# A change to a kernel

A Trainium2 kernel in Tile. Each change is traced through the code before it is run; then its result is given, and at the end why.

## The inputs

The reference program's inputs, by name, type and shape:

~~~text
L0_attn_x: float32 [8, 1024, 256]
L0_attn_w_qkva: float32 [768, 256]
L0_attn_gamma: float32 [256]
L0_ffn_router_w: float32 [256, 8]
L0_ffn_w0_kernel: float32 [8, 256, 1368]
L0_ffn_w1_kernel: float32 [8, 256, 1368]
L0_ffn_wo_kernel: float32 [8, 1368, 256]
~~~

## The kernel

This version passes the check below. Parts that the changes do not touch are left out, as marked.

~~~python
from contextlib import ExitStack
import concourse.bass as bass
import concourse.tile as tile
from concourse import mybir
from concourse.masks import make_identity, make_upper_triangular
from concourse._compat import with_exitstack
FP = mybir.dt.float32
I32 = mybir.dt.int32
BF = mybir.dt.bfloat16
AF = mybir.ActivationFunctionType
ALU = mybir.AluOpType
AX = mybir.AxisListType
@with_exitstack
def kernel_body(
    ctx: ExitStack,
    tc: tile.TileContext,
    x: bass.AP,
    w_qkva: bass.AP,
    gamma: bass.AP,
    router_w: bass.AP,
    w0: bass.AP,
    w1: bass.AP,
    wo: bass.AP,
    out: bass.AP,
):
    nc = tc.nc
    P = 128
    B, N, D = x.shape
    NE, _, H = w0.shape
    KC = D // P
    G, S = B, N
    CAP = (int(2.0 * S / NE) + 3) // 4 * 4
    NH = CAP // P
    U = 512
    UT = U // P
    UPG = S // U
    TPG = S // P
    NC_H = -(-H // P)
    HS = [min(P, H - c * P) for c in range(NC_H)]
    HF = H // P
    EPS = 1e-5
    GB = 2
    NB = G // GB
    T = GB * TPG
    UB = GB * UPG
    NS = -(-NC_H // 2)
    FRONT = UB + 2
    SQ = 32
    SW = [min(2 * P, H - s * 2 * P) for s in range(NS)]
    const = ctx.enter_context(tc.tile_pool(name="const", bufs=1))
    wpool = ctx.enter_context(tc.tile_pool(name="weights", bufs=5))
    pa = ctx.enter_context(tc.tile_pool(name="tokens", bufs=1))
    pg = ctx.enter_context(tc.tile_pool(name="gate", bufs=1))
    route = ctx.enter_context(tc.tile_pool(name="route", bufs=2))
    pb = ctx.enter_context(tc.tile_pool(name="experts", bufs=2))
    dram = ctx.enter_context(tc.tile_pool(name="dram", bufs=1, space=bass.MemoryType.DRAM))
    psum = ctx.enter_context(tc.tile_pool(name="psum", bufs=1, space=bass.MemoryType.PSUM))
    def bank(tag, name):
        return psum.tile([P, 512], FP, tag=tag, name=name, bufs=1)
    side = ["aside"]
    def ps_a(name):
        if len(side) > 1:
            side.append(side.pop(0))
        return bank(side[-1], name)
    picked = [None]
    def ps(name):
        return bank(picked[0], name) if picked[0] else ps_a(name)
    gam = const.tile([P, KC], FP, tag="gam", name="gam")
    nc.scalar.dma_start(gam, gamma.rearrange("(c p) -> p c", p=P))
    CT = 32
    wr = const.tile([P, KC, CT], FP, tag="wr", name="wr")
    nc.gpsimd.memset(wr, 0.0)
    nc.scalar.dma_start(wr[:, :, :NE], router_w.rearrange("(c p) e -> p c e", p=P))
    wq_sb = [pb.tile([P, 3, D], FP, tag="xc", name=f"wq_{i}", bufs=2) for i in range(2)]
    def load_x(u):
        b, hf = divmod(u, UPG)
        t = pa.tile([P, UT, D], FP, tag="xt", name=f"xt{u}", bufs=4)
        nc.sync.dma_start(t, x[b, hf * U : (hf + 1) * U, :].rearrange("(i p) d -> p i d", p=P))
        return t
    def load_w(b, e, s):
        lo, w = s * 2 * P, SW[s]
        a = wpool.tile([P, 2, KC, 2 * P], FP, tag="w01", name=f"w01_{b}_{e}_{s}", bufs=5)
        nc.sync.dma_start(a[:, 0, :, :w], w0[e, :, lo : lo + w].rearrange("(k p) h -> p k h", p=P))
        nc.sync.dma_start(a[:, 1, :, :w], w1[e, :, lo : lo + w].rearrange("(k p) h -> p k h", p=P))
        return a
    def load_wo(b, e, s):
        lo, w = s * 2 * P, SW[s]
        o = wpool.tile([P, 2, D], FP, tag="wo", name=f"wo_{b}_{e}_{s}")
        if w == 2 * P:
            nc.sync.dma_start(o, wo[e, lo : lo + w, :].rearrange("(c p) d -> p c d", p=P))
        else:
            nc.sync.dma_start(o[:w, 0, :], wo[e, lo : lo + w, :])
        return o
# ... lines 94 to 101 left out
    ident = const.tile([P, P], FP, tag="ident", name="ident")
    make_identity(nc, ident)
    before = const.tile([P, P], FP, tag="before", name="before")
    make_upper_triangular(nc, before, val=1.0, diag=False)
    nc.gpsimd.tensor_scalar(before, before, -1.0, None, ALU.add)
    ones = const.tile([P, P], FP, tag="ones", name="ones")
    nc.gpsimd.memset(ones, 1.0)
    slots = const.tile([P, CAP], BF, tag="slots", name="slots")
    nc.gpsimd.iota(slots, pattern=[[1, CAP]], base=0, channel_multiplier=0,
                   allow_small_or_imprecise_dtypes=True)
    desc = const.tile([P, NE], FP, tag="desc", name="desc")
    nc.gpsimd.iota(desc, pattern=[[-1, NE]], base=NE, channel_multiplier=0,
                   allow_small_or_imprecise_dtypes=True)
    rows = const.tile([P, 2, TPG], FP, tag="rows", name="rows")
# ... lines 116 to 119 left out
    on = const.tile([P, 2 * GB * NE * TPG], FP, tag="on", name="on")
    nc.gpsimd.memset(on, 1.0)
    nc.gpsimd.memset(on.rearrange("p (n j) -> p n j", j=TPG)[:, :, 0], 0.0)
    digits = const.tile([P, NE], FP, tag="digits", name="digits")
# ... lines 124 to 133 left out
    power = const.tile([P, 2, UT], FP, tag="power", name="power")
    nc.gpsimd.memset(power, -0.5)
    class Step:
        def __init__(self, key, parts, needs=(), weight=0, banks=0, lag=0.2, rank=0, then=()):
            self.key, self.parts, self.lag, self.rank = key, list(parts), lag, rank
            self.needs = [needs, *then]
            self.weight, self.banks, self.at, self.end = weight, banks, 0, 0.0
            self.far = None, 0
        def __call__(self):
            while self.at < len(self.parts):
                self.at += 1
                self.parts[self.at - 1][2]()
        @property
        def done(self):
            return self.at == len(self.parts)
    wT = const.tile([P, KC, 3 * D], FP, tag="wT", name="wT")
    def weight_step(k, half):
        at = {}
        def turn():
            at["pw"] = ps(f"pw_{k}_{half}")
            for c in range(3):
                nc.tensor.transpose(
                    at["pw"][:, c * P : (c + 1) * P], wq_sb[half][:, c, k * P : (k + 1) * P], ident,
                )
        def scale():
            nc.scalar.activation(
                wT[:, k, half * 3 * P : (half + 1) * 3 * P], at["pw"][:, : 3 * P],
                AF.Copy, scale=gam[:, k : k + 1],
            )
        return Step(("W", k, half), [("PE", 0.4, turn), ("ACT", 0.58, scale)], banks=1, rank=-1)
    xn_d = [dram.tile([S, D], FP, tag=f"xn{g}", name=f"xn{g}") for g in range(G)]
    y_d = [dram.tile([NE * CAP, D], FP, tag=f"y{g}", name=f"y{g}") for g in range(G)]
    x1_d = [dram.tile([U, D], FP, tag=f"x1{u}", name=f"x1{u}") for u in range(G * UPG)]
    logits, gates, yrow, tok = {}, {}, {}, {}
    def moments(t, src, nm, half):
        if half == 0:
            t["st"] = pa.tile([P, UT, 6], FP, tag="bst", name=f"bst_{nm}", bufs=3)
            t["mv"] = pa.tile([P, UT, 2], FP, tag="bmv", name=f"bmv_{nm}", bufs=8)
        for i in range(half * UT // 2, (half + 1) * UT // 2):
            nc.vector.bn_stats(t["st"][:, i, :], src[:, i, :])
            nc.vector.bn_aggr(t["mv"][:, i, :], t["st"][:, i, :])
    def roots(t, nm):
        k = 2 if nm[0] == "a" else 1
        r = t["r"] = pa.tile([P, k, UT], FP, tag=f"r{k}", name=f"r_{nm}", bufs=4)
        nc.gpsimd.tensor_scalar(r[:, 0, :], t["mv"][:, :, 1], EPS, None, ALU.add)
        if k == 2:
            nc.gpsimd.tensor_scalar(r[:, 1, :], t["mv"][:, :, 1], 1e-37, None, ALU.max)
        nc.gpsimd.tensor_tensor(r, r, power[:, :k, :], ALU.pow)
    def scale_rows(dst, src, mv, rs, half):
        for i in range(half * UT // 2, (half + 1) * UT // 2):
            nc.vector.tensor_scalar(
                dst[:, i, :], src[:, i, :], mv[:, i, 0:1], rs[:, i : i + 1],
                ALU.subtract, ALU.mult,
            )
    def to_channels(pt, src, k):
        for i in range(UT):
            nc.tensor.transpose(
                pt[:, i * P : (i + 1) * P], src[:, i, k * P : (k + 1) * P], ident
            )
    alone = [True]
    carry, last_choice = {}, {}
    def unit_steps(u):
# ... lines 196 to 198 left out
        def load():
            if u + 1 < G * UPG and u + 1 not in xts:
                xts[u + 1] = load_x(u + 1)
        def first_norm():
            r, mv = t["r"], t["mv"]
            sc = t["sc"] = pa.tile([P, UT], FP, tag="sc", name=f"sc_{u}", bufs=4)
            nc.vector.scalar_tensor_tensor(
                sc, r[:, 0, :], 1e12 * float(D) ** 0.5, r[:, 1, :], ALU.mult, ALU.min
            )
            t["h"] = pa.tile([P, UT, D], FP, tag="h", name=f"h_{u}")
            if alone[0]:
                t["off"] = pa.tile([P, UT], FP, tag="off", name=f"off_{u}", bufs=4)
                nc.vector.scalar_tensor_tensor(
                    t["off"], mv[:, :, 0], -1.0, sc, ALU.mult, ALU.mult
                )
        def first_rows(half):
            if "off" not in t:
                scale_rows(t["h"], xts[u], t["mv"], t["sc"], half)
                return
            for i in range(half * UT // 2, (half + 1) * UT // 2):
                nc.scalar.activation(
                    t["h"][:, i, :], xts[u][:, i, :], AF.Identity,
                    bias=t["off"][:, i : i + 1], scale=t["sc"][:, i : i + 1],
                )
        def h_channels(k):
            if "hT" not in t:
                t["hT"] = pa.tile([P, KC, U], FP, tag="hT", name=f"hT_{u}", bufs=2)
            t["ph", k] = ps(f"pt_h{u}_{k}")
            to_channels(t["ph", k], t["h"], k)
        def rows_to_memory():
            t["hd"] = dram.tile([U, D], FP, tag="h", name=f"hd_{u}", bufs=2)
            nc.sync.dma_start(t["hd"].rearrange("(i p) d -> p i d", p=P), t["h"])
        def squares_of(what):
            rows = t["hd"] if what == "h" else xn_d[b][hf * U : (hf + 1) * U, :]
            t["sq"] = pa.tile([P, KC, U // SQ, SQ], FP, tag="sqt", name=f"sq{what}_{u}", bufs=2)
            read_squares(t["sq"], rows)
        def turn_squares_of(what, k):
            if what + "T" not in t:
                t[what + "T"] = pa.tile(
                    [P, KC, U], FP, tag=what + "T", name=f"{what}T_{u}", bufs=2 if what == "h" else 1
                )
            nc.vector.transpose(t[what + "T"][:, k, :], t["sq"][:, k].rearrange("p t c -> p (t c)"))
        def project(c, nm):
            pp = t[nm, c] = ps(f"p{nm}_{u}_{c}")
            for k in range(KC):
                nc.tensor.matmul(
                    pp, lhsT=wT[:, k, c * P : (c + 1) * P], rhs=t["hT"][:, k, :],
                    start=(k == 0), stop=(k == KC - 1),
                )
        def gate_a(c):
            at = t["at", c] = pa.tile([P, U], FP, tag="at", name=f"at_{u}_{c}", bufs=2)
            nc.scalar.activation(at, t["a", 2 * KC + c], AF.Tanh, scale=0.5)
        def gate_half(c):
            nc.gpsimd.tensor_scalar(t["at", c], t["at", c], 0.5, 0.5, ALU.mult, ALU.add)
        def scan(c):
            y = t["y", c] = pa.tile([P, U], FP, tag=f"y{c}", name=f"y_{u}_{c}", bufs=1)
            first = 0.0 if hf == 0 else carry.pop((u - 1, c))
            nc.vector.tensor_tensor_scan(y, t["at", c], t["kv", KC + c], first, ALU.mult, ALU.add)
        def carry_on(c):
            if hf == 0:
                carry[u, c] = pa.tile([P, 1], FP, tag=f"carry{c}", name=f"carry_{u}_{c}", bufs=2)
                nc.gpsimd.tensor_copy(carry[u, c], t["y", c][:, U - 1 : U])
        def mix(c):
            if "oT" not in t:
                t["oT"] = pa.tile([P, KC, U], FP, tag="oT", name=f"oT_{u}")
            nc.vector.tensor_tensor(t["oT"][:, c, :], t["q", c], t["y", c], ALU.mult)
        def turn_back(j):
            po = t["po", j] = ps(f"po_{u}_{j}")
            for i in range(2):
                for c in range(KC):
                    nc.tensor.transpose(
                        po[:, i * D + c * P : i * D + (c + 1) * P],
                        t["oT"][:, c, (2 * j + i) * P : (2 * j + i + 1) * P],
                        ident,
                    )
        def to_tokens(j):
            xs = xts[u][:, 2 * j : 2 * j + 2, :].rearrange("p i d -> p (i d)")
            nc.vector.tensor_tensor(xs, t["po", j], xs, ALU.add)
        def keep_x1():
            nc.sync.dma_start(x1_d[u].rearrange("(i p) d -> p i d", p=P), xts[u])
        def second_norm(half):
            if half == 0:
                t["xn"] = pa.tile([P, UT, D], FP, tag="xn", name=f"xn_{u}", bufs=1)
            scale_rows(t["xn"], xts[u], t["mv"], t["r"][:, 0, :], half)
            if half == 1:
                xts.pop(u)
        def keep_xn():
            nc.sync.dma_start(
                xn_d[b][hf * U : (hf + 1) * U, :].rearrange("(i p) d -> p i d", p=P), t["xn"]
            )
        def x_channels(k):
            if "xnT" not in t:
                t["xnT"] = pa.tile([P, KC, U], FP, tag="xnT", name=f"xnT_{u}", bufs=1)
            t["px", k] = ps(f"pt_x{u}_{k}")
            to_channels(t["px", k], t["xn"], k)
        def router():
            if ub == 0:
                logits[blk] = route.tile([P, T, NE], FP, tag="logits", name=f"logits{blk}", bufs=1)
            pl = t["pl"] = ps(f"pl_{u}")
            for k in range(KC):
                for i in range(UT):
                    nc.tensor.matmul(
                        pl[i * CT : (i + 1) * CT, :P], lhsT=wr[:, k, :],
                        rhs=t["xnT"][:, k, i * P : (i + 1) * P], start=(k == 0),
                        stop=(k == KC - 1), tile_position=(0, i * CT), skip_group_check=True,
                    )
        def keep_scores():
            t["scores"] = t["xnT"][:, 0, :P]
            nc.scalar.copy(t["scores"], t["pl"][:, :P])
        def turn_scores():
            t["pl"] = ps(f"pt_l{u}")
            nc.tensor.transpose(t["pl"][:, :P], t["scores"], ident)
        def keep_logits():
            nc.scalar.copy(
                logits[blk][:, ub * UT : (ub + 1) * UT, :],
                t["pl"][:, :P].rearrange("p (i c) -> p i c", c=CT)[:, :, :NE],
            )
        rank = u if u < UB else 5 + u
        def step(key, parts, needs, weight, banks=0, then=()):
            parts = [(p[0], p[1], lambda p=p: p[2](*p[3:])) for p in parts]
            early = 1.5 if key[0] in ("moments", "rows", "hT") else 0.0
            return Step((*key, u), parts, needs, weight, banks, rank=rank - early, then=then)
        w, two = u - 1, range(2)
# ... lines 322 to 338 left out
        for c in two:
            mixer += [
                step(("a", c), [("PE", 1.73, project, 2 * KC + c, "a"), ("ACT", 0.6, gate_a, c),
                                ("POOL", 0.62, gate_half, c)],
                     [("hT", 0, u), ("hT", 1, u), ("W", 0, 1), ("W", 1, 1)], 6, 1, [[("scan", c, w)] + [("a", 0, u)][:c]]),
                step(("scan", c), [("PE", 1.73, project, KC + c, "kv"), ("DVE", 1.25, scan, c),
                                   ("POOL", 0.15, carry_on, c)],
                     [("hT", 0, u), ("hT", 1, u), ("W", 0, 0), ("W", 1, 0)], 13, 1,
# ... lines 347 to 374 left out
        after_mixer.insert(
            -2, step(("scores",), [("PE", 0.7, router), ("ACT", 0.3, keep_scores)],
                 [("xnT", 0, u), ("xnT", 1, u)] + ([("softmax", blk - 1, g) for g in two] if ub == 0 else []), 6, 1))
        if u >= FRONT:
            def far(f, key, pumps):
                f.far = (*key, u), pumps
                return f
            def squares(what, after):
                return [
                    far(step((what + " in",), [("SP", 3.0, squares_of, what)], (), 0), after, 1),
                    Step(None, []),
                ] + [far(step((what + "T", k), [("DVE", 0.6, turn_squares_of, what, k)], (), 6),
                         (what + " in",), 2) for k in two]
            i = next(i for i, f in enumerate(before_mixer) if f.key == ("hT", 0, u))
            before_mixer[i:] = [step(("h out",), [("SP", 0.4, rows_to_memory)], (), 0),
                                Step(None, [])] + squares("h", ("h out",))
            i = next(i for i, f in enumerate(after_mixer) if f.key == ("xnT", 0, u))
            after_mixer[i : i + 2] = squares("xn", ("normed", 1))
            for f in before_mixer + mixer + after_mixer:
                near = {("rows", 0): ("moments", 1), ("a", 0): ("hT", 1), ("scores",): ("xnT", 1)}
                if f.key and f.key[:-1] in near:
                    far(f, near[f.key[:-1]], 1)
        return before_mixer, mixer, after_mixer
    gate_tiles = {}
    def gate_steps(n, groups):
        V = nc.vector
# ... lines 401 to 405 left out
        def over_e(a):
            return a.unsqueeze(2).to_broadcast([P, nt, NE])
        def ten(tag, shape, dt=FP):
            if tag not in v:
                v[tag] = pg.tile(shape, dt, tag=tag, name=f"{tag}_{n}")
            return v[tag]
        def by_tile(tag, shape):
            a = ten(tag, shape)
            w[tag] = a[:, :, ts] if shape[1] == 2 else a[:, ts]
            return w[tag]
        def softmax():
            if n not in gates:
                gates[n] = route.tile([P, 2, T], FP, tag="gates", name=f"gates{n}", bufs=3)
                yrow[n] = route.tile([P, 2, T], I32, tag="yrow", name=f"yrow{n}", bufs=3)
                tok[n] = route.tile([P, GB, NH, NE], I32, tag="tok", name=f"tok{n}", bufs=2)
            L = logits[n][:, ts]
            raw = by_tile("raw", [P, T, NE])
            red = by_tile("red", [P, T])
            V.tensor_reduce(red, L, AX.X, ALU.max)
            tt(raw, L, over_e(red), ALU.subtract)
        def exps():
            nc.scalar.activation(w["raw"], w["raw"], AF.Exp)
        def softmax_sum():
            raw, red = w["raw"], w["red"]
            V.tensor_reduce(red, raw, AX.X, ALU.add)
            V.reciprocal(red, red)
            tt(raw, raw, over_e(red), ALU.mult)
        def top(r, half):
            raw = w["raw"]
            if r == 0 and half == 0:
                by_tile("gt", [P, 2, T])
                by_tile("ms", [P, 2, T])
# ... lines 438 to 451 left out
        def counts():
            first = ten("mt", [P, 2 * GB * NE * TPG])[:, : 2 * ng * NE * TPG]
            total = ten("mc", [P, 2 * GB * NE * TPG])[:, : 2 * ng * NE * TPG]
            by_expert = first.rearrange("p (r g e j) -> p r g j e", r=2, g=ng, e=NE)
            for g in range(ng):
                V.tensor_copy(by_expert[:, :, g], w["m"][:, :, g * TPG : (g + 1) * TPG, :])
            V.tensor_tensor_scan(total, on[:, : 2 * ng * NE * TPG], first, 0.0, ALU.mult, ALU.add)
            w["mc"] = total.rearrange("p (r g e j) -> p r g j e", r=2, g=ng, e=NE)
        k = 2 * nt * NE
        def positions():
            m, mc = w["m"], w["mc"]
            pos_ps = w["pos_ps"] = ps(f"pos_{n}_{g0}")
            for r in range(2):
                for g in range(ng):
                    cols = slice((r * ng + g) * TPG * NE, (r * ng + g + 1) * TPG * NE)
                    nc.tensor.matmul(pos_ps[:, cols], lhsT=before,
                                     rhs=m[:, r, g * TPG : (g + 1) * TPG, :].rearrange("p t e -> p (t e)"),
                                     start=True, stop=False)
                    nc.tensor.matmul(pos_ps[:, cols], lhsT=ones, rhs=mc[:, r, g], start=False, stop=True)
            nc.tensor.matmul(pos_ps[:, k : k + ng * NE], lhsT=ones, rhs=mc[:, 0, :, TPG - 1, :],
                             start=True, stop=True)
        def keep_positions():
            w["at"] = ten("at", [P, 2 * T * NE + GB * NE])[:, : k + ng * NE]
            nc.scalar.copy(w["at"], w["pos_ps"][:, : k + ng * NE])
        def full_experts():
            w["cnt"] = ten("cnt", [P, GB, NE])[:, gs]
            V.tensor_scalar(
                w["cnt"].rearrange("p g e -> p (g e)"), w["at"][:, k:], float(CAP), None, ALU.min
            )
        def places():
            m, cnt = w["m"], w["cnt"]
            pm = w["pm"] = v["mt"].rearrange("p (r t e) -> p r t e", r=2, e=NE)[:, :, :nt]
            pv = w["at"][:, :k].rearrange("p (r t e) -> p r t e", r=2, e=NE)
            tt(pm[:, 0], pv[:, 0], m[:, 0], ALU.mult)
            tt(
                pm[:, 1].rearrange("p (g j) e -> p g j e", g=ng),
                pv[:, 1].rearrange("p (g j) e -> p g j e", g=ng),
                cnt.unsqueeze(2).to_broadcast([P, ng, TPG, NE]),
                ALU.add,
            )
            tt(pm[:, 1], pm[:, 1], m[:, 1], ALU.mult)
        def kept():
            pos = by_tile("pos", [P, 2, T])
            V.tensor_reduce(pos, w["pm"], AX.X, ALU.add)
            keep = by_tile("keep", [P, 2, T])
            V.tensor_scalar(keep, pos, float(CAP), None, ALU.is_lt)
            tt(pos, pos, keep, ALU.mult)
        def output_places():
# ... lines 500 to 503 left out
            if n == NB - 1:
# ... lines 505 to 510 left out
                last_pos = route.tile([P, T], FP, tag="last_pos", name="last_pos", bufs=1)
                last_gate = route.tile([P, T], FP, tag="last_gate", name="last_gate", bufs=1)
# ... lines 513 to 517 left out
                tt(row, g7, p7, ALU.mult)
            else:
                tt(row, ms, pos, ALU.add)
        def slot_tokens():
            m, keep = w["m"], w["keep"]
            if "tn" not in v:
                nc.gpsimd.memset(ten("tn", [P, (2 * T + 1) * 2 * NE], BF), 0.0)
            tn = v["tn"][:, : 2 * T * 2 * NE].rearrange("p (r t k e) -> p r t k e", r=2, t=T, k=2)[:, :, ts]
# ... lines 526 to 538 left out
        def one_hot(gl, part):
            pos = w["pos"]
            for q in range(part * 4, part * 4 + 4):
                r, j = divmod(q, TPG)
                t = (gl - g0) * TPG + j
                at = pg.tile([P, CAP], BF, tag="oneh", name=f"oneh_{n}_{gl}_{q}", bufs=16)
                eng = nc.gpsimd if ng < GB and part == 3 else V
                eng.tensor_scalar(at, slots, pos[:, r, t : t + 1], None, ALU.is_equal)
                hot[gl, q] = at
        def tokens(gl, part):
            if part == 0:
                w["ptok"] = ps(f"ptok_{n}_{gl}")
            for q in range(part * 4, part * 4 + 4):
                r, j = divmod(q, TPG)
                first = (r * T + gl * TPG + j) * 2 * NE
                at = (q % 4) * CT
                nc.tensor.matmul(
                    w["ptok"][at : at + CT, :CAP], lhsT=v["tn"][:, first : first + CT],
                    rhs=hot.pop((gl, q)), start=(part == 0), stop=(part == 3),
                    tile_position=(0, at), skip_group_check=True,
                )
        def keep_digits():
            w["digits"] = ten("mt", [P, 2 * GB * NE * TPG])[:, :CAP]
            nc.scalar.copy(w["digits"], w["ptok"][:, :CAP])
        def table(gl):
            w["ptok"] = ps(f"ptab_{n}_{gl}")
            for hh in range(NH):
                nc.tensor.matmul(
                    w["ptok"][:, hh * NE : (hh + 1) * NE],
                    lhsT=w["digits"][:, hh * P : (hh + 1) * P], rhs=digits, start=True, stop=True,
                )
        def keep_table(gl):
            V.tensor_copy(
                tok[n][:, gl].rearrange("p h e -> p (h e)"), w["ptok"][:, : NH * NE]
            )
        made = []
        def step(key, parts, weight, banks=0, needs=(), then=(), rank=-2 + 5.5 * (g0 == 0)):
            made.append(Step((key, n, g0), parts, list(needs) or [made[-1].key], weight, banks,
                             rank=rank, then=then))
# ... lines 578 to 591 left out
        for gl in groups:
            hots = [(f"one_hot{gl}{q}", n, g0) for q in range(4)]
            for q in range(4):
                at = ("POOL", 1.4) if ng < GB and q == 3 else ("DVE", 0.84)
                step(hots[q][0], [(*at, lambda gl=gl, q=q: one_hot(gl, q))], 13, needs=[("kept", n, g0)])
            step(f"tokens{gl}",
# ... lines 598 to 605 left out
    def combine_steps(n):
        xs, rows_of, spare = {}, {}, []
        def spare_rows():
            r = []
            for pool, tag, k in ((pb, "xc", 2), (pa, "h", 1), (pa, "oT", 1), (pb, "sq", 1),
                                 (pa, "sqt", 2)):
                for i in range(k):
                    t = pool.tile([P, UT, D], FP, tag=tag, name=f"far_{tag}_{i}", bufs=k)
                    r += [t[:, q, :] for q in range(UT)]
            return r + [
                pb.tile([P, D], FP, tag="yg", name=f"far_yg_{i}", bufs=4) for i in range(4)
            ]
        def fetch(u, i):
            b, hf = divmod(u, UPG)
            if i == 0:
                if n == NB - 1:
                    xs[u] = pa.tile([P, UT, D], FP, tag="xt", name=f"xc{u}", bufs=4)
                    late_rows[u] = xs[u]
                    if u == n * UB:
                        spare.extend(spare_rows())
                else:
                    xs[u] = pb.tile([P, UT, D], FP, tag="xc", name=f"xc{u}", bufs=2)
# ... lines 628 to 631 left out
            for r in range(2):
                if n == NB - 1:
                    yg = spare.pop(0)
                else:
                    yg = pb.tile([P, D], FP, tag="yg", name=f"yg_{u}_{i}_{r}", bufs=4)
# ... lines 637 to 641 left out
        def add(u, i, vector=True):
            b, hf = divmod(u, UPG)
            t = (u - n * UB) * UT + i
            for r, yg in enumerate(rows_of.pop((u, i))):
                gate, row = gates[n][:, r, t : t + 1], xs[u][:, i, :]
                if vector:
                    nc.vector.scalar_tensor_tensor(row, yg, gate, row, ALU.mult, ALU.add)
                else:
                    nc.gpsimd.tensor_scalar(yg, yg, gate, None, ALU.mult)
                    nc.gpsimd.tensor_tensor(row, row, yg, ALU.add)
            if i == UT - 1 and n < NB - 1:
                nc.sync.dma_start(
                    out[b, hf * U : (hf + 1) * U, :].rearrange("(i p) d -> p i d", p=P),
# ... lines 655 to 659 left out
    def last_expert_steps():
        lo = (NB - 1) * UB
        def by_token(u, j):
            at = pa.tile([P, 2, CAP], FP, tag="at", name=f"sent_{u}_{j}", bufs=2)
            for i in range(2):
                t = (u - lo) * UT + 2 * j + i
                nc.vector.tensor_scalar(
                    at[:, i, :], slots, last_choice["pos"][:, t : t + 1], last_choice["gate"][:, t : t + 1],
                    ALU.is_equal, ALU.mult,
                )
            places_of[u, j] = at
        def by_slot(u, j):
            if j == 0:
                places_of[u] = pa.tile(
# ... lines 674 to 689 left out
    def add_last_expert(u, ot):
        b, hf = divmod(u, UPG)
        for j in range(2):
            pc = bank(("z0", "z1", "pb", "aside")[(2 * u + j) % 4], f"pc_{u}_{j}")
            for i in range(2):
                for hh in range(NH):
# ... lines 696 to 700 left out
            xs = late_rows[u][:, 2 * j : 2 * j + 2, :].rearrange("p i d -> p (i d)")
            nc.vector.tensor_tensor(xs, pc, xs, ALU.add)
            r0 = hf * U + j * 2 * P
            nc.sync.dma_start(
                out[b, r0 : r0 + 2 * P, :].rearrange("(i p) d -> p i d", p=P),
                late_rows[u][:, 2 * j : 2 * j + 2, :],
            )
    units = [(n, e) for n in range(NB) for e in range(NE)]
    sets = [(n, e, s) for n, e in units for s in range(NS)]
    w01, wos, sums, inputs, cols, tbs, rows_d, squares = {}, {}, {}, {}, {}, {}, {}, {}
    def gather_unit(n, e, groups=range(GB)):
        if (n, e) not in inputs:
            inputs[n, e] = pb.tile([P, UT, D], FP, tag="xg", name=f"xg_{n}_{e}", bufs=1)
        for gl, hh in [(gl, hh) for gl in groups for hh in range(NH)]:
            nc.gpsimd.indirect_dma_start(
                out=inputs[n, e][:, gl * NH + hh, :], out_offset=None, in_=xn_d[n * GB + gl][:, :],
                in_offset=bass.IndirectOffsetOnAxis(ap=tok[n][:, gl, hh, e : e + 1], axis=0),
            )
    def input_step(n, e, k):
        at = {}
        def turn():
            if (n, e) not in cols:
                cols[n, e] = pb.tile([P, KC, GB, CAP], FP, tag="xT", name=f"xT_{n}_{e}")
            at["pt"] = ps(f"px_{n}_{e}_{k}")
            for q in range(UT):
                nc.tensor.transpose(
                    at["pt"][:, q * P : (q + 1) * P], inputs[n, e][:, q, k * P : (k + 1) * P], ident
                )
        def keep():
            nc.scalar.copy(cols[n, e][:, k, :, :].rearrange("p g s -> p (g s)"), at["pt"])
        return Step(("px", k), [("PE", 0.44, turn), ("ACT", 0.59, keep)],
                    [("gather", g) for g in range(GB)], banks=1, rank=-2)
    def by_turner(n, e):
        return e > 0 and (n, e) != units[1]
    def rows_out(n, e):
        rows_d[n, e] = dram.tile([GB * CAP, D], FP, tag="rows", name=f"rows_{n}_{e}", bufs=2)
        nc.sync.dma_start(
            rows_d[n, e].rearrange("(q p) d -> p q d", p=P), inputs.pop((n, e))
        )
    def read_squares(dst, rows):
        by = rows.rearrange("(t p) (k a c) -> a p k t c", p=SQ, k=KC, c=SQ)
        for a in range(P // SQ):
            nc.sync.dma_start(dst[a * SQ : (a + 1) * SQ], by[a])
    def squares_in(n, e):
        squares[n, e] = pb.tile([P, KC, GB * CAP // SQ, SQ], FP, tag="sq", name=f"sq_{n}_{e}", bufs=1)
        read_squares(squares[n, e], rows_d.pop((n, e)))
    def turn_squares(n, e, k):
        if (n, e) not in cols:
            cols[n, e] = pb.tile([P, KC, GB, CAP], FP, tag="xT", name=f"xT_{n}_{e}")
        nc.vector.transpose(
            cols[n, e][:, k].rearrange("p g s -> p (g s)"),
            squares[n, e][:, k].rearrange("p t c -> p (t c)"),
        )
    def column_sums(n, e, half):
        xT = cols[n, e]
        b11, b12, b21, b22 = xT[:, 0, 0], xT[:, 0, 1], xT[:, 1, 0], xT[:, 1, 1]
        if half == 0:
            tbs[n, e] = pb.tile([P, 4, CAP], FP, tag="tb", name=f"tb_{n}_{e}")
        tb = tbs[n, e]
        t1, t3, t2, t4 = (tb[:, i, :] for i in range(4))
        V = nc.vector
        if half == 0:
            V.tensor_tensor(tb[:, :2, :], xT[:, :, 1], xT[:, 0], ALU.subtract)
            return
        V.tensor_tensor(t2, b22, t1, ALU.subtract)
        V.tensor_tensor(t4, b21, t2, ALU.subtract)
        cols[n, e] = b11, b21, b22, t1, t2, t3, t4
    def row_sums(j):
        n, e, s = sets[j]
        w = SW[s]
        (a11, a12), (a21, a22) = [[w01[j][:, r, k, :w] for k in range(KC)] for r in range(2)]
        sb = pb.tile([P, 4, 2 * P], FP, tag="sb", name=f"sb_{n}_{e}_{s}")
        s1, s2, s3, s4 = (sb[:, i, :w] for i in range(4))
        eng = nc.vector if j >= len(sets) - NS + 2 else nc.gpsimd
        eng.tensor_tensor(s1, a21, a22, ALU.add)
        eng.tensor_tensor(s2, s1, a11, ALU.subtract)
        eng.tensor_tensor(s3, a11, a21, ALU.subtract)
        eng.tensor_tensor(s4, a12, s2, ALU.subtract)
        sums[j] = a11, a12, a22, s1, s2, s3, s4
    osums = {}
    def plain(n, e):
        return n == NB - 1 and e >= NE - 2
    def out_sums(j):
        n, e, s = sets[j]
        if s == NS - 1 or plain(n, e):
            return
        a11, a12, a21, a22 = [
            wos[j][:, k, i * P : (i + 1) * P] for i in range(2) for k in range(2)
        ]
        so = pb.tile([P, 4, P], FP, tag="so", name=f"so_{n}_{e}_{s}", bufs=2)
        s1, s2, s3, s4 = (so[:, i, :] for i in range(4))
        eng = nc.gpsimd
        eng.tensor_tensor(s1, a21, a22, ALU.add)
        eng.tensor_tensor(s2, s1, a11, ALU.subtract)
        eng.tensor_tensor(s3, a11, a21, ALU.subtract)
        eng.tensor_tensor(s4, a12, s2, ALU.subtract)
        osums[j] = a11, a12, a22, s1, s2, s3, s4
    class Set:
        def __init__(self, j):
            self.j = j
            self.n, self.e, self.s = sets[j]
            self.nq = min(2, NC_H - 2 * self.s)
            self.hs = HS[2 * self.s]
            self.wide = slice(0, self.nq * CAP)
            self.a = sums.pop(j)
            self.b = cols[self.n, self.e]
        def mm(self, ps, a, b, first):
            hs = self.hs
            for i in range(self.nq):
                nc.tensor.matmul(
                    ps[:hs, i * CAP : (i + 1) * CAP], lhsT=a[:, i * hs : (i + 1) * hs], rhs=b,
                    start=first and i == 0, stop=True, skip_group_check=True,
                )
        def ten(self, tag, nm, bufs):
            t = pb.tile([P, 2 * CAP], FP, tag=tag, name=f"{nm}_{self.n}_{self.e}_{self.s}", bufs=bufs)
            return t[: self.hs, self.wide]
        def cut(self, ps):
            return ps[: self.hs, self.wide]
    ys = {}
    def keep_output(n, e, gl, ps):
        ot = pb.tile([P, NH, D], FP, tag="ot", name=f"ot_{n}_{e}_{gl}")
        nc.scalar.copy(ot.rearrange("p h d -> p (h d)"), ps)
        if (n, e) == units[-1]:
            ys[gl] = ot
            return
        store_output(n, e, gl, ot)
    def store_output(n, e, gl, ot):
        nc.sync.dma_start(
            y_d[n * GB + gl][e * CAP : (e + 1) * CAP, :].rearrange("(h p) d -> p h d", p=P), ot
        )
    def outputs(st, part):
        gl, hh = divmod(part, 2)
        n, e, s, hs = st.n, st.e, st.s, st.hs
        if part % 2 == 0 and s == 0:
            ys[n, e, gl] = bank(f"y{gl}", f"py_{n}_{e}_{gl}")
        po = ys[n, e, gl]
        for i in range(st.nq):
            nc.tensor.matmul(
                po[:, hh * D : (hh + 1) * D],
                lhsT=st.hid[:hs, gl, i, hh * P : (hh + 1) * P], rhs=wos[st.j][:hs, i, :],
                start=(s == 0 and hh == 0 and i == 0), stop=True, skip_group_check=True,
            )
        if part % 2 == 1 and s == NS - 1:
            keep_output(n, e, gl, ys.pop((n, e, gl)))
    ACC = {"p1": (0, 0), "p6": (0, 1), "p2": (1, 0), "p3": (1, 1), "p7": (2, 0), "p5": (2, 1),
           "p4": (3, 0), "x": (3, 1)}
    def add_product(st, name, lhsT, rhs):
        n, e = st.n, st.e
        i, half = ACC[name]
        fresh = (n, e, i) not in ys
        if fresh:
            ys[n, e, i] = bank(f"y{i}", f"acc_{n}_{e}_{i}")
        nc.tensor.matmul(
            ys[n, e, i][:, half * CAP : (half + 1) * CAP], lhsT=lhsT, rhs=rhs,
            start=fresh, stop=True, skip_group_check=True,
        )
    def hid_sums(st, half):
        b11, b12, b21, b22 = [st.hid[:, g, k, :] for k in range(2) for g in range(2)]
        V = nc.vector
        if half == 0:
            st.tw = pb.tile([P, 4, CAP], FP, tag="tw", name=f"tw_{st.n}_{st.e}_{st.s}", bufs=2)
            V.tensor_tensor(st.tw[:, :2, :], st.hid[:, 1], st.hid[:, :, 0], ALU.subtract)
            return
        t1, t3, t2, t4 = (st.tw[:, i, :] for i in range(4))
        V.tensor_tensor(t2, b22, t1, ALU.subtract)
        V.tensor_tensor(t4, b21, t2, ALU.subtract)
        st.t = t1, t2, t3, t4
    def out_work(st):
        if plain(st.n, st.e):
            return [lambda q=q: outputs(st, q) for q in range(4)]
        if st.s == NS - 1:
            def one(name, g, i):
                hs = st.hs
                add_product(st, name, wos[st.j][:hs, 0, i * P : (i + 1) * P], st.hid[:hs, g, 0, :])
# ... lines 875 to 884 left out
    def join_outputs(n, e, part):
        V = nc.vector
        acc = {k: ys[n, e, i] for k, (i, half) in ACC.items()}
        halves = [acc[k].rearrange("p (h s) -> p h s", h=2) for k in ("p1", "p2", "p7", "p4")]
        if part == 0:
            u = yts["u"] = pb.tile([P, 3, CAP], FP, tag="u", name=f"u_{n}_{e}", bufs=1)
# ... lines 891 to 894 left out
        if part == 1:
            yt = yts[n, e] = pb.tile([P, 2, GB, CAP], FP, tag="yT", name=f"yT_{n}_{e}", bufs=1)
            V.tensor_tensor(yt[:, :, 0, :], yts["u"][:, 0::2, :], halves[1], ALU.add)
            return
        u, yt = yts.pop("u"), yts[n, e]
        V.tensor_tensor(
            yt[:, :, 1, :], u[:, 1:3, :],
            halves[2][:, 1:2, :].to_broadcast([P, 2, CAP]), ALU.add,
        )
        V.tensor_tensor(yt[:, :, 1, :], yt[:, :, 1, :], halves[3], ALU.add)
        for i in range(4):
            ys.pop((n, e, i))
    def turn_outputs(n, e, gl):
        yq = pb.tile([P, 2, CAP // SQ, SQ], FP, tag="ot", name=f"yq_{n}_{e}_{gl}")
        nc.vector.transpose(
            yq, yts[n, e][:, :, gl, :].rearrange("p i (t s) -> p i t s", s=SQ)
        )
        rows = y_d[n * GB + gl][e * CAP : (e + 1) * CAP, :].rearrange(
            "(t p) (i a c) -> a p i t c", p=SQ, i=2, c=SQ
        )
        for a in range(P // SQ):
            nc.sync.dma_start(rows[a], yq[a * SQ : (a + 1) * SQ])
        if gl == GB - 1:
            yts.pop((n, e))
    def first_sum(st):
        st.c12 = st.ten("cg", "c12", 3)
        nc.vector.tensor_tensor(st.c12, st.snap1, st.cut(st.pb), ALU.add)
    def first_gate(st):
        nc.scalar.activation(st.c12, st.c12, AF.Gelu_apprx_tanh)
    def second_gate(st):
        h22 = st.h2[: st.hs, 1, st.wide]
        nc.vector.tensor_tensor(h22, h22, st.c12, ALU.mult)
    def run_set(j, last, due, pump, between):
        V, A = nc.vector, nc.scalar
        st = Set(j)
        a11, a12, a22, s1, s2, s3, s4 = st.a
        b11, b21, b22, t1, t2, t3, t4 = st.b
        nm = f"{st.n}_{st.e}_{st.s}"
        z, p_b = bank(f"z{j % 2}", f"z_{nm}"), bank("pb", f"pb_{nm}")
        st.pb = p_b
        st.hid = pb.tile([P, GB, 2, CAP], FP, tag="hid", name=f"hid_{nm}", bufs=3)
        st.h2 = st.hid.rearrange("p g c s -> p g (c s)")
        zz = st.cut(z)
        work = [f for o in due for f in out_work(o)]
        summed = last and last.s < NS - 1 and not plain(last.n, last.e)
        joined = units[units.index((st.n, st.e)) - 1] if st.s == 1 and j > NS else None
        if joined and plain(*joined):
            joined = None
        if st.s == 1:
            shares = [1, 1, 0, 2, 0]
        elif len(due) > 1:
            shares = [1, 1, 2, 2, 2]
        elif due and plain(due[0].n, due[0].e):
            shares = [1, 0, 1, 1, 1]
        else:
            shares = [0, 2, 1, 3, 1] if st.s == 2 else [2, 0, 1, 3, 1]
        def products():
            for _ in range(min(len(work), shares.pop(0))):
                work.pop(0)()
        st.mm(z, a11, b11, True)
        snap0 = st.ten("snap", "sn0", 4)
        A.copy(snap0, zz)
        if last:
            first_gate(last)
        products()
        spare = f"z{1 - j % 2}"
        p_a = bank(spare, f"pa_{nm}")
        st.mm(p_a, a12, b21, True)
        c11 = st.ten("cg", "c11", 3)
        V.tensor_tensor(c11, snap0, st.cut(p_a), ALU.add)
        if last:
            second_gate(last)
        products()
        st.mm(z, s2, t2, False)
        st.snap1 = st.ten("snap", "sn1", 4)
        A.copy(st.snap1, zz)
        if joined:
            join_outputs(*joined, 0)
        products()
        st.mm(p_b, s1, t1, True)
        st.mm(z, s3, t3, False)
        snap2 = st.ten("snap", "sn2", 4)
        paces[0] = A.copy(snap2, zz)
        A.activation(c11, c11, AF.Gelu_apprx_tanh)
        V.tensor_tensor(st.h2[: st.hs, 1, st.wide], snap2, st.cut(p_b), ALU.add)
        if joined:
            join_outputs(*joined, 1)
        elif summed:
            hid_sums(last, 0)
        products()
        side[:] = [spare, "aside"]
        pump()
        side[:] = ["aside", spare]
        between()
        side[:] = ["aside"]
        st.mm(z, a22, t4, False)
        V.tensor_tensor(st.h2[: st.hs, 0, st.wide], zz, c11, ALU.mult)
        if joined:
            join_outputs(*joined, 2)
        products()
        st.mm(p_b, s4, b22, False)
        first_sum(st)
        if joined:
            hid_sums(last, 0)
        if summed:
            hid_sums(last, 1)
        pump()
        return st
    def blend(*lists):
        order = [((i + 0.5) / len(a), k, f) for k, a in enumerate(lists) for i, f in enumerate(a)]
        return [f for _, _, f in sorted(order, key=lambda x: x[:2])]
    def front():
        made = [weight_step(k, half) for half in (1, 0) for k in range(KC)]
        for u in range(FRONT):
            made += [f for part in units_of[u] for f in part if f.parts]
        for g in range(GB):
            made += [f for f in gate_steps(0, [g]) if f.parts]
            made.append(Step(("gather", g), [("POOL", 2.5, lambda g=g: gather_unit(0, 0, [g]))],
                             [(f"table{g}", 0, g)] + [("normed", 1, UPG * g + i) for i in range(UPG)]
                             + [("gather", 0)][:g], lag=3.0, rank=-2 + 5.5 * (g == 0)))
        made += [input_step(0, 0, k) for k in range(KC)]
        made += [Step(("columns", half), [("DVE", 0.76, lambda half=half: column_sums(0, 0, half))],
                      [("px", 0), ("px", 1), ("columns", 0)][: 2 + half], rank=-2) for half in range(2)]
        made.append(Step(("row sums",), [("POOL", 3.0, lambda: row_sums(0))], [("hT", 0, UB - 1)], rank=4.5))
        made = [f for f in made if f.key != ("load", 0)]
        by_key = {f.key: f for f in made}
# ... lines 1021 to 1024 left out
        def ready(f):
            on = f.parts[f.at][0]
            t = f.end + 0.2 if f.at else 5.0 if f.key[0] in ("W", "moments") else 0.0
            for k in f.needs[f.at] if f.at < len(f.needs) else ():
                if k in by_key:
                    if not by_key[k].done:
                        return None
                    o = by_key[k]
                    t = max(t, o.end + (o.lag if o.lag > 0.2 or o.parts[-1][0] != on else 0.0))
            if f.banks and not f.at:
                if not bank_free:
                    return None
                t = max(t, min(bank_free.values()))
            return t
        while not all(f.done for f in goal):
            now = []
            for i, f in enumerate(made):
                if not f.done:
                    t = ready(f)
                    if t is not None:
                        now.append((max(t, engine[f.parts[f.at][0]]), f.rank, i, f))
            first = min(now, key=lambda c: c[:3])
            on, us, _ = first[3].parts[first[3].at]
            wait = first[0] + max(0.2, 0.4 * us)
            at, _, _, f = min(
                (c for c in now if c[3].parts[c[3].at][0] == on and c[0] <= wait), key=lambda c: c[1:3]
            )
            _, us, run = f.parts[f.at]
            if f.banks and f.at == 0:
                held[f.key] = min(bank_free, key=bank_free.get)
                del bank_free[held[f.key]]
# ... lines 1056 to 1058 left out
            f.end = engine[on] = at + us
            if f.done and f.banks:
                bank_free[held[f.key]] = f.end + 0.2
        for f in made:
# ... lines 1063 to 1066 left out
    def blend(*lists):
        order = [((i + 0.5) / len(a), k, f) for k, a in enumerate(lists) for i, f in enumerate(a)]
        return [f for _, _, f in sorted(order, key=lambda x: x[:2])]
    def token_steps():
        lists, steps, gate = [], [], []
        for u in range(UB, G * UPG + 1):
            now = [units_of[u][1]] if u < G * UPG else []
            if u > UB:
                now.append(units_of[u - 1][2])
            else:
                steps += units_of[u][0]
            if u + 1 < G * UPG:
# ... lines 1079 to 1082 left out
            if gate:
                lists.append(steps)
                steps, gate = [], []
            if u > UB and u % UB == 0:
                gate = gate_steps(u // UB - 1, list(range(GB)))
        lists.append(steps + gate)
        return [[f for f in a if f.parts == [] or not f.done] for a in lists]
    AHEAD = 4
    def load_set(j):
        if j < len(sets):
            w01[j] = load_w(*sets[j])
    def load_out(j):
        if 0 <= j < len(sets):
            wos[j] = load_wo(*sets[j])
# ... lines 1097 to 1104 left out
    def due_in(st):
        if plain(st.n, st.e):
            return max(st.j + 1, len(sets) - 2 * NS + 2)
        return st.j + 2
    PUMPS = 2 * NE * NS
    with tc.manual_schedule():
        last, pending, late = None, [], [[] for _ in range(UB)]
        for n in range(NB):
            plan = {}
            load = [12 * (k % (2 * NS) in (2, 3)) + 7 * (k % (2 * NS) in (4, 5, 7, 8, 9, 10))
                    for k in range(PUMPS)]
            def at_pump(k, f, w=0):
                plan.setdefault(k, []).append(f)
                load[k] += w
            if n > 0:
                for i, (fetch, add) in enumerate(combine_steps(n - 1)):
                    at_pump(13 + i * 14 // 3, fetch)
                    at_pump(15 + i * 14 // 3, add, 11)
            if n + 1 < NB:
# ... lines 1124 to 1126 left out
                for k in range(PUMPS - 8):
                    done += load[k]
                    free = 1
                    while steps and done + steps[0].weight / 2 <= share * (k + 1):
                        key, pumps = steps[0].far
                        if k < placed.get(key, -pumps) + pumps:
# ... lines 1133 to 1137 left out
                        placed[steps[0].key] = k
                        at_pump(k, steps.pop(0))
                for f in steps:
                    at_pump(PUMPS - 8, f)
                at_pump(PUMPS - 7, lambda n=n: gather_unit(n + 1, 0))
            if n == NB - 1:
                for i, f in enumerate(last_expert_steps()):
                    at_pump(8 + 2 * i, f)
                for i, (fetch, add) in enumerate(combine_steps(n)):
                    k = PUMPS - 2 * NS + 2 + i * 10 // 16
                    at_pump(k, lambda fetch=fetch: paced(fetch))
                    if k + 5 < PUMPS - 2:
                        at_pump(k + 5, add)
                    else:
                        late[i // UT].append(add)
            def paced(f):
                with tc.issue_after(paces[0].ins):
                    f()
            at = [0]
            def pump():
                for f in plan.pop(at[0], []):
                    f()
                j, half = at[0] // 2 + n * NE * NS, at[0] % 2
                e, s = at[0] // (2 * NS), j % NS
                nxt = (n, e + 1) if e + 1 < NE else (n + 1, 0)
                later = (n, e + 2) if e + 2 < NE else (n + 1, 1)
                if half == 0:
                    if j == 0:
                        gather_unit(0, 1)
                    if s == NS - 1 and e + 2 != NE and later in units:
                        gather_unit(*later)
                if nxt in units:
                    if by_turner(*nxt):
                        for k, f in enumerate((rows_out, squares_in)):
                            if (s, half) == (k, 1):
                                f(*nxt)
                        if (s, half) in ((3, 1), (4, 0)):
                            turn_squares(*nxt, 1 - half)
                    if s == (4, 5)[1 - half]:
                        column_sums(*nxt, 1 - half)
                before = (n, e - 1) if e > 0 else (n - 1, NE - 1)
                if s == 2 and before in yts:
                    turn_outputs(*before, half)
                at[0] += 1
            def between():
                q = at[0] // 2
                e, s = q // NS, q % NS
                nxt = (n, e + 1) if e + 1 < NE else (n + 1, 0)
                slots = (3, 4)
                if nxt in units and not by_turner(*nxt):
                    for k in range(KC):
                        if s == slots[k]:
                            input_step(*nxt, k)()
            for j in range(n * NE * NS, (n + 1) * NE * NS):
                if j + 1 < len(sets):
                    row_sums(j + 1)
                if j > 0:
                    out_sums(j - 1)
                due = [o for o in pending if due_in(o) <= j]
                pending = pending[len(due):]
                last = run_set(j, last, due, pump, between)
                pending.append(last)
                load_set(j + AHEAD)
                load_out(j + AHEAD - 1)
        first_gate(last)
        second_gate(last)
        for o in pending:
            for part in range(4):
                outputs(o, part)
        for i, u in enumerate(range((NB - 1) * UB, NB * UB)):
            for q, f in enumerate(late[i]):
                f(vector=q % 2 == 0)
            add_last_expert(u, ys[u // UPG - (NB - 1) * GB])
_INS = ['L0_attn_x', 'L0_attn_w_qkva', 'L0_attn_gamma', 'L0_ffn_router_w',
        'L0_ffn_w0_kernel', 'L0_ffn_w1_kernel', 'L0_ffn_wo_kernel']
_OUTS = [((8, 1024, 256), 'float32')]
def kernel(**inputs):
    import numpy as _np
    import concourse.bacc as _bacc
    import concourse.tile as _tile
    from concourse import mybir as _mybir
    from concourse.bass_utils import run_bass_kernel_spmd as _run
    nc = _bacc.Bacc("TRN2", target_bir_lowering=False, num_devices=1)
    arrays, args = {}, []
    for name in _INS:
        a = _np.ascontiguousarray(inputs[name])
        arrays[f"in_{name}_dram"] = a
        args.append(nc.dram_tensor(f"in_{name}_dram", a.shape, _mybir.dt.from_np(a.dtype), kind="ExternalInput").ap())
    for i, (shape, dtype) in enumerate(_OUTS):
        dt = _mybir.dt.from_np(_np.dtype(dtype))
        args.append(nc.dram_tensor(f"out_{i}_dram", shape, dt, kind="ExternalOutput").ap())
    with _tile.TileContext(nc) as tc:
        kernel_body(tc, *args)
# ... lines 1231 to 1234 left out
~~~

## The check

Each version is built for the chip and then run in the instruction-level simulator with its race detector on. The run must end, and the outputs must be finite and agree with the reference within bounds. A version can fail by a data race, a semaphore race, a deadlock, NaN or inf, wrong values, a read of memory that it has not written, or a refusal by the build. The simulator fills memory that was never written with NaN and refuses most reads of bytes that still belong to an earlier tile. Tile gives a tile its slot at its first write; tiles of one tag take their slots in the order in which the code first writes them, while other ready work may be reordered; a deadlock over slots is found when the kernel is built.

## Change 1, to the kernel above

~~~diff
--- before.py
+++ after.py
@@ -730,8 +730,6 @@
             nc.scalar.copy(cols[n, e][:, k, :, :].rearrange("p g s -> p (g s)"), at["pt"])
         return Step(("px", k), [("PE", 0.44, turn), ("ACT", 0.59, keep)],
                     [("gather", g) for g in range(GB)], banks=1, rank=-2)
-    def by_turner(n, e):
-        return e > 0 and (n, e) != units[1]
     def rows_out(n, e):
         rows_d[n, e] = dram.tile([GB * CAP, D], FP, tag="rows", name=f"rows_{n}_{e}", bufs=2)
         nc.sync.dma_start(
@@ -924,7 +922,7 @@
     def second_gate(st):
         h22 = st.h2[: st.hs, 1, st.wide]
         nc.vector.tensor_tensor(h22, h22, st.c12, ALU.mult)
-    def run_set(j, last, due, pump, between):
+    def run_set(j, last, due, pump):
         V, A = nc.vector, nc.scalar
         st = Set(j)
         a11, a12, a22, s1, s2, s3, s4 = st.a
@@ -984,8 +982,6 @@
         products()
         side[:] = [spare, "aside"]
         pump()
-        side[:] = ["aside", spare]
-        between()
         side[:] = ["aside"]
         st.mm(z, a22, t4, False)
         V.tensor_tensor(st.h2[: st.hs, 0, st.wide], zz, c11, ALU.mult)
@@ -1167,27 +1163,22 @@
                     if s == NS - 1 and e + 2 != NE and later in units:
                         gather_unit(*later)
                 if nxt in units:
-                    if by_turner(*nxt):
-                        for k, f in enumerate((rows_out, squares_in)):
-                            if (s, half) == (k, 1):
-                                f(*nxt)
-                        if (s, half) in ((3, 1), (4, 0)):
-                            turn_squares(*nxt, 1 - half)
-                    if s == (4, 5)[1 - half]:
-                        column_sums(*nxt, 1 - half)
+                    first = nxt[1] == 0
+                    later = (nxt == units[1])
+                    at_half = 2 * s + half
+                    if at_half == (7 if first else 1 + 2 * later):
+                        rows_out(*nxt)
+                    if at_half == (8 if first else 3 + 2 * later):
+                        squares_in(*nxt)
+                    for k in range(KC):
+                        if at_half == (10 if first else 7 + k):
+                            turn_squares(*nxt, k)
+                        if at_half == 9 + k + first:
+                            column_sums(*nxt, k)
                 before = (n, e - 1) if e > 0 else (n - 1, NE - 1)
                 if s == 2 and before in yts:
                     turn_outputs(*before, half)
                 at[0] += 1
-            def between():
-                q = at[0] // 2
-                e, s = q // NS, q % NS
-                nxt = (n, e + 1) if e + 1 < NE else (n + 1, 0)
-                slots = (3, 4)
-                if nxt in units and not by_turner(*nxt):
-                    for k in range(KC):
-                        if s == slots[k]:
-                            input_step(*nxt, k)()
             for j in range(n * NE * NS, (n + 1) * NE * NS):
                 if j + 1 < len(sets):
                     row_sums(j + 1)
@@ -1195,7 +1186,7 @@
                     out_sums(j - 1)
                 due = [o for o in pending if due_in(o) <= j]
                 pending = pending[len(due):]
-                last = run_set(j, last, due, pump, between)
+                last = run_set(j, last, due, pump)
                 pending.append(last)
                 load_set(j + AHEAD)
                 load_out(j + AHEAD - 1)
~~~

### Trace

1. The hunks, in the diff's order.
- `by_turner` is deleted. It chose which units take their columns through DRAM and `nc.vector.transpose`.
- `run_set` loses the parameter `between`.
- In `run_set`, `side[:] = ["aside", spare]` and `between()` go. PSUM banks z0/z1 and aside are touched.
- In `pump`, `rows_out`, `squares_in`, `turn_squares` and `column_sums` get new pump numbers through `at_half`. Tags xg, sq, xT, tb and the DRAM tag rows are touched.
- `def between()` and its `input_step(*nxt, k)()` go.
- The call of `run_set` loses an argument.

2. Constants. D = 256 gives KC = 2, and S = 1024. `bank` has 512 columns and `mm` writes two pieces of CAP columns, while `to_broadcast([P, 2, CAP])` stands beside halves of a bank; CAP = 256 fits both, and this gives NE = 8 and NH = 2. The load table names pumps up to 10 modulo `2 * NS`, and `s in (4, 5)` needs NS of at least 6. With NS = 6 there are 12 pumps per expert, `at_half` runs 0 to 11, and PUMPS = 96. B = 8 with GB = 2 gives NB = 4. NE and NS are inferred here.

3. Names and arity. Does anything still call `by_turner` or `between`? The printed users of `by_turner` were inside `pump`, now rewritten, and `between`, now deleted; the call `between()` in `run_set` is gone too, and `run_set(j, last, due, pump)` matches its new definition. `later` is rebound to a bool after `gather_unit(*later)` has used the tuple, and each pump computes the tuple anew. `9 + k + first` adds a bool as 0 or 1. This closes.

4. Ordinary units, for example nxt = (0, 3). `first` and `later` are False. `rows_out` falls at 1, `squares_in` at 3, `turn_squares` at 7 and 8, `column_sums` at 9 and 10. The old code gave (s, half) = (0,1), (1,1), (3,1), (4,0) and then (4,1), (5,0), which are the same numbers. In the loop, at 7 k = 0 turns, at 8 k = 1 turns, at 9 the first sums run, at 10 the second. Both turns precede the sums, so nothing alters here.

5. Unit (0, 1), with `later` True. `gather_unit(0, 1)` is issued at pump 0. `rows_out` is at 3, `squares_in` at 5, the turns at 7 and 8, the sums at 9 and 10. Is xg free for the next gather? `rows_out` pops the input at 3, and `gather_unit(0, 2)` comes at s = 5, half 0, which is 10, writing the single xg slot after that DMA in code order. The DRAM rows are written at 3 and read at 5 through the same tile, which Tile tracks. The Trainium skill warns that two DMAs on one queue are not ordered without a completion wait; here the dependence is on a pool tile, so Tile emits that wait. This unit closes.

6. Units (n+1, 0), reached while e = 7 in batch n. Gather: `at_pump(PUMPS - 7, ...)` is pump 89 = 7·12 + 5, so `at_half` is 5. `rows_out` at 7 reads xg after that and pops it. `squares_in` at 8 allocates sq, whose one buffer was last read by the turns of (n, 7) at pump 80, 12 pumps before 92. `gather_unit(n+1, 1)` at 10 creates the next xg tile after `rows_out`. At that pump the plan's entries run ahead of these calls. No slot is taken while an earlier tile still waits on a later instruction, so no cycle appears.

7. The loop for the same unit at `at_half` = 10, by hand, n = 0, nxt = (1, 0).
- k = 0: `if at_half == (10 if first else 7 + k)` is true, so `turn_squares(1, 0, 0)` creates the xT tile and writes `cols[n, e][:, 0]`.
- Still k = 0: `if at_half == 9 + k + first` is 10 == 10, so `column_sums(1, 0, 0)` is emitted now.
- k = 1: `turn_squares(1, 0, 1)` is emitted and writes `cols[n, e][:, 1]`. 10 == 11 is false.
- At 11, k = 1: `column_sums(1, 0, 1)`.
So the first sums stand ahead of the second turn.

8. Does the first half of the sums need k = 1? With half 0 it runs `V.tensor_tensor(tb[:, :2, :], xT[:, :, 1], xT[:, 0], ALU.subtract)`. xT is `[P, KC, GB, CAP]`, so `xT[:, :, 1]` takes both values of the KC axis at g = 1, a [128, 2, 256] operand whose second row is `xT[:, 1, 1]`. `xT[:, 0]` is only k = 0. Thus 256 columns of `xT[:, 1, 1]` are read, and their only writer for this unit is `turn_squares(..., 1)`. The old route wrote them earlier: `input_step` at s = 3 and s = 4 in `between`, with the sums at (4, 1).

9. Could another writer or a reorder save it? `front` calls `input_step` only for (0, 0), and no printed line else writes `cols[1, 0]`. The region runs under `tc.manual_schedule()`, and both instructions are on VectorE. A tracker of accesses sees a read followed by a write and orders them as written, so it keeps the wrong order rather than mending it.

10. What lies in those bytes? xT uses pool `pb` with two buffers. The tiles go (0,0), (0,1), and so on; (1, 0) is the ninth and takes the slot that (0, 6) had. The tile gets that slot at the first turn, which fills only the k = 0 half. The k = 1 half therefore holds the columns of (0, 6). The check refuses most reads of bytes that still belong to an earlier tile. If it did not, t3 would be a difference with another expert's tokens.

11. Remaining places. Without `between`, the aside bank loses two users and `side` returns to `["aside"]` right after the pump, so PSUM demand falls. `cols[...]` becomes the seven-part tuple at 11, and the next `Set` reads it after that. `turn_squares` is a VectorE transpose of 32 by 32 blocks in SBUF, the same operand shapes as in step 4. No buffer grows. The bodies of `front` and the like are partly left out and do not bear on this order.

12. Weighing. The fault of steps 7 and 8 occurs at pump 94 of batch 0, on every schedule, and again at the ends of the next two batches. No earlier deadlock, build refusal or race was found. The forecast is that the simulator stops when `column_sums(1, 0, 0)` reads the unwritten half of the xT tile; wrong values would be the outcome only if that read were let through.

Verdict before the run: it reads memory that it has not written, or goes out of bounds (chance of passing: 3 in 100).

### Result

The version read memory that it had not written, or went out of bounds.

~~~text
RuntimeError: Attempt to read data for sbuf tensor xT_1_0_4910 (id: 895) accessed memory that's potentially conflicting with
  - xT_0_6_3833 (line 747, id: 686)
~~~

## Trying a fix

Steps 7, 8 and 10 found it: `xT_1_0_4910` is the tile read too early, and `xT_0_6_3833`, to which line 747 and id 686 belong, is the slot's earlier tenant. Both turns must precede the sums; splitting the loop keeps every pump number.

~~~diff
--- before.py
+++ after.py
@@ -1174,4 +1174,5 @@
                         if at_half == (10 if first else 7 + k):
                             turn_squares(*nxt, k)
+                    for k in range(KC):
                         if at_half == 9 + k + first:
                             column_sums(*nxt, k)
~~~

At `at_half` 10 both `turn_squares` calls now write all of `xT` before the first `column_sums`; the second half follows at 11, before the next `Set` reads `cols`. Other units keep their order, and no buffer is added. The remaining risk is a later fault that the stop hid, chiefly in the tags xg or sq at a batch's end, but the counts in step 6 leave both slots free in time. Chance of passing: 90 in 100.

The patched version passed the check.

The pass confirms that with both turns ahead of the first sums the simulator finds no further fault in this version; the patched version was not run on a chip. The patch cures the fault: the emitted order changes only for units (n + 1, 0), and no part of the change is given up. Turning at `9 if first` instead of `10 if first` would also put both turns first; no run tested that.

## Why change 1 failed

The deciding point is the emitted order: a read emitted ahead of the write that it needs stays ahead of it, because tracking accesses orders that write after the read and cannot move it forward. In the passing kernel `between` ran `input_step` at s = 3 and 4, before the sums at (4, 1).

A chip would compute wrong values too, though this was not run: the Trainium skill on TensorE calls DVE strict FIFO, so t3 would use old columns.

The trace in hindsight. Steps 7 and 8 decided it: the hand-run loop at `at_half` = 10, then the operand `xT[:, :, 1]` spanning both k. Step 10 named the slot's earlier tile. Recounted: 7·12 + 10 = 94, and the ninth tile over two buffers falls on the seventh's slot. NE = 8 and NS = 6 in step 2 were inferred, and of these the fault needs only that `at_half` reaches 10. The result settles the question of step 9: nothing reordered the turn ahead of the sums. The patched version's pass agrees with steps 5 and 6, which found no race or deadlock, for the simulator only.

To carry over. When one loop over k both emits a producer for each k and conditionally a consumer, run the trip where several k share one time slot and check that the consumer's operand does not span a k not yet emitted.
